# A change to a kernel

A Trainium2 kernel in Tile for eight cores. Each change is traced through the code before it is run; then its result is given, and at the end why.

## The inputs

From the reference program:

~~~python
kernel_name = 'mk_seq_preln_d1_jaxref_r8_752ed8'
~~~

The reference program's inputs, by name, type and shape, before any split over the cores:

~~~text
L0_attn_x: bfloat16 [8, 512, 128]
L0_attn_W_spec: bfloat16 [128, 128]
L0_attn_W_decay: bfloat16 [128, 64]
L0_attn_b_decay: bfloat16 [64]
L0_attn_freqs: bfloat16 [64]
L0_attn_W_out: bfloat16 [128, 128]
L0_ffn_w_q: bfloat16 [128, 2048]
L0_ffn_bn_gamma: bfloat16 [2048]
L0_ffn_bn_beta: bfloat16 [2048]
L0_ffn_keys: bfloat16 [8, 32, 2, 128]
L0_ffn_down_embed: bfloat16 [1024, 128]
L0_ffn_up_embed: bfloat16 [1024, 128]
~~~

## The kernel

This version passes the check below. Lines that stand in the diff are not repeated here, as marked.

~~~python
import math
from contextlib import ExitStack
from concourse import mybir
A = mybir.AluOpType
AF = mybir.ActivationFunctionType
AX = mybir.AxisListType
f32 = mybir.dt.float32
f16 = mybir.dt.float16
bf = mybir.dt.bfloat16
i32 = mybir.dt.int32
MAGIC = 12582912.0
def input_shard_spec():
    return {"L0_attn_x": (("core_a", "core_b", "hbm"), None, None)}
def kernel(tc, ins, outs):
    nc = tc.nc
    V, G, S, T = nc.vector, nc.gpsimd, nc.scalar, nc.tensor
    out = outs[0]
    groups = [list(range(8))]
    with tc.sbuf_pool(name="sb", bufs=1) as p, tc.sbuf_pool(name="wk", bufs=4) as wk, \
            tc.psum_pool(name="ps", bufs=1) as pp:
        def mm(name):
            return pp.tile([128, 512], f32, name=name, tag="mm", bufs=6)
        def tr(name, shape):
# ... lines 24 to 31 stand in the diff
            ld(fr[i * 64:i * 64 + 64, :], ins["L0_attn_freqs"].rearrange("(f o) -> f o", o=1))
        wsp = p.tile([128, 128], bf, name="wsp")
        ld(wsp[:], ins["L0_attn_W_spec"][:, :])
        wdc = p.tile([128, 64], bf, name="wdc")
        ld(wdc[:], ins["L0_attn_W_decay"][:, :])
        for i in range(2):
            ld(bd[i * 64:i * 64 + 64, :], ins["L0_attn_b_decay"].rearrange("(f o) -> f o", o=1))
        wq = p.tile([128, 2048], bf, name="wq")
        ld(wq[:], ins["L0_ffn_w_q"][:, :])
        wo = p.tile([128, 128], bf, name="wo")
        ld(wo[:], ins["L0_attn_W_out"][:, :])
        wos = p.tile([128, 128], bf, name="wos")
        ld(wos[0:64, :], ins["L0_attn_W_out"][64:128, :])
        ld(wos[64:128, :], ins["L0_attn_W_out"][0:64, :])
        ky = p.tile([128, 4, 128], bf, name="ky")
        ld(ky[:], ins["L0_ffn_keys"].rearrange("h k e d -> (h k e) d").rearrange("(q p) d -> p q d", p=128))
        dn = p.tile([128, 8, 128], bf, name="dn")
        ld(dn[:], ins["L0_ffn_down_embed"].rearrange("(q p) d -> p q d", p=128))
        gb = p.tile([32, 128], bf, name="gb")
        ld(gb[0:16, :], ins["L0_ffn_bn_gamma"].rearrange("(c p) -> c p", p=128))
        ld(gb[16:32, :], ins["L0_ffn_bn_beta"].rearrange("(c p) -> c p", p=128))
# ... lines 53 to 66 stand in the diff
            pid_i = p.tile([128, 128], i32, name="pid_i")
            G.iota(pid_i[:], [[1, 128]], base=0, channel_multiplier=-1)
            mhalf = p.tile([128, 2], f32, name="mhalf")
            G.memset(mhalf[:], -0.5)
            sgn = p.tile([128, 1], f32, name="sgn")
            G.memset(sgn[0:64, :], -sc2)
            G.memset(sgn[64:128, :], sc2)
            hpi = p.tile([128, 1], f32, name="hpi")
            G.memset(hpi[:], 0.5 * math.pi)
            ones_bf = p.tile([128, 1], bf, name="ones_bf")
# ... lines 77 to 143 stand in the diff
                us = mm(f"uss{c}")
                T.matmul(us[0:64, 0:256], lhsT=wsp[:, 64:128], rhs=xT1[c][:], start=True, stop=True)
                T.matmul(us[64:128, 0:256], lhsT=wsp[:, 0:64], rhs=xT1[c][:], start=True, stop=True)
                uu = mm(f"ups{c}")
                T.matmul(uu[:, 0:256], lhsT=wsp[:], rhs=xT1[c][:], start=True, stop=True)
                dd_ = mm(f"dps{c}")
                for i in range(2):
                    T.matmul(dd_[i * 64:i * 64 + 64, 0:256], lhsT=wdc[:], rhs=xT1[c][:], start=True, stop=True)
                ups.append(uu)
                uss.append(us)
                dps.append(dd_)
                th.append(p.tile([128, 256], f32, name=f"th{c}"))
# ... lines 156 to 166 stand in the diff
            y1 = [p.tile([128, 256], bf, name=f"y1{c}") for c in range(2)]
# ... lines 168 to 180 stand in the diff
                for c in range(4):
                    T.transpose(tw[:, c, :], wq[:, (b * 4 + c) * 128:(b * 4 + c) * 128 + 128], ident[:])
                S.copy(wqT[:, b * 4:b * 4 + 4, :], tw[:])
            prep_wq(0)
            prep_wq(1)
            readout(0)
            V.tensor_tensor_scan(gg[:, sl[1]], dec[1][:], m1[1][:], gg[:, 255:256], A.mult, A.add)
# ... lines 188 to 220 stand in the diff
            for k in range(4):
                T.matmul(tps[k][:], lhsT=csb[:, 0:128], rhs=wq[:, k * 512:k * 512 + 512], start=True, stop=True)
            for c in range(16):
                T.matmul(sps[:, c:c + 1], lhsT=wq[:, c * 128:c * 128 + 128], rhs=csb[:, 128:129], start=True, stop=True, skip_group_check=True)
            for k in range(4):
                ks_ = slice(k * 512, k * 512 + 512)
                if k % 2 == 1:
                    tsb = p.tile([128, 512], bf, name=f"tsb{k}")
                    S.copy(tsb[:], tps[k][:])
                    V.tensor_tensor(prod[:, ks_], tsb[:], wq[:, ks_], A.mult)
                else:
# ... lines 232 to 253 stand in the diff
            V.tensor_tensor(ms[:], mu, mu, A.mult)
            var = p.tile([128, 16], f32, name="var")
            V.tensor_tensor(var[:], tot[:, 16:32], ms[:], A.subtract)
            V.tensor_scalar(var[:], var[:], 0.0, None, A.max)
            lv = p.tile([128, 16], f32, name="lv")
# ... lines 259 to 315 stand in the diff
                m8 = wk.tile([128, 16, 8], f32, name="m8")
# ... lines 317 to 335 stand in the diff
                    V.max(v8[:, h, :], cs[:, h, :])
                src = wk.tile([128, 3, 64], f16, name="src")
                v8i = v8[:].bitcast(i32).rearrange("p a b -> p (a b)")
# ... lines 339 to 406 stand in the diff
~~~

## The check

Each version is built for the chip and then run in the instruction-level simulator with its race detector on. The run must end, and the outputs must be finite and agree with the reference within bounds. A version can fail by a data race, a semaphore race, a deadlock, NaN or inf, wrong values, a read of memory that it has not written, or a refusal by the build. The simulator fills memory that was never written with NaN and refuses most reads of bytes that still belong to an earlier tile. Tile gives a tile its slot at its first write; tiles of one tag take their slots in the order in which the code first writes them, while other ready work may be reordered; a deadlock over slots is found when the kernel is built. The race detector takes semaphore waits and drains, with what follows from them, as order. Queue order serves between TensorE's matmuls and transposes, except in the row-tile case below; on another engine it does not order a compute instruction's write after an earlier compute instruction's read, whatever the distance. It also counts as data races, when nothing orders them, two engines on one PSUM bank and 32-partition quadrant, reads included; two matmuls from different row tiles of one tiling mode into one bank and quadrant; and two Pool instructions in which different Q7 cores both read or both write the same 16 partitions, the cores being counted from each operand's start partition. A wait on an engine's compute instruction covers its earlier compute instructions. Most reads of SBUF or PSUM bytes last written under another tensor's name are refused, padding included.

## Change 1, to the kernel above

~~~diff
--- before.py
+++ after.py
@@ -24,8 +24,9 @@
             return pp.tile(shape, bf, name=name, tag="tr", bufs=2)
         def ld(dst, src):
             nc.sync.dma_start(out=dst, in_=src)
-        x_sb = p.tile([128, 4, 128], bf, name="x_sb")
-        ld(x_sb[:], ins["L0_attn_x"][0].rearrange("(t p) d -> p t d", p=128))
+        x_sb = p.tile([128, 2, 2, 128], bf, name="x_sb")
+        for c in range(2):
+            ld(x_sb[:, c, :, :], ins["L0_attn_x"][0, c * 256:c * 256 + 256, :].rearrange("(p i) d -> p i d", i=2))
         fr = p.tile([128, 1], bf, name="fr")
         bd = p.tile([128, 1], bf, name="bd")
         for i in range(2):
@@ -53,14 +54,14 @@
         up = p.tile([128, 16, 128], bf, name="up")
         for i in range(2):
             ld(up[i * 64:i * 64 + 64, :, :], ins["L0_ffn_up_embed"].rearrange("(a b) d -> a b d", b=16))
-        every = p.tile([128, 8, 32], f32, name="every")
-        mine = p.tile([128, 32], f32, name="mine")
-        eo = [p.tile([128, 8, 128], bf, name=f"eo{t}") for t in range(4)]
-        mo = [p.tile([128, 128], bf, name=f"mo{t}") for t in range(4)]
+        every = p.tile([128, 8, 33], f32, name="every")
+        mine = p.tile([128, 33], f32, name="mine")
+        eo = [p.tile([64, 8, 256], bf, name=f"eo{t}") for t in range(4)]
+        mo = [p.tile([64, 256], bf, name=f"mo{t}") for t in range(4)]
         ET = mybir.EngineType
         sc2 = 2.0 * math.pi * (1.0 - 1e-6)
-        with tc.collective(replica_groups=groups, shared_outs=[every[:]] + [e[:] for e in eo], sems=5) as cc, ExitStack() as order:
-            order.enter_context(tc.manual_schedule(engines={ET.PE, ET.Activation, ET.DVE, ET.Pool}))
+        with tc.collective(replica_groups=groups, shared_outs=[every[:]] + [e[:] for e in eo], sems=5) as cc, \
+                tc.manual_schedule(engines={ET.PE, ET.Activation, ET.DVE, ET.Pool}):
             S.preload_act_table_set("silu_and_others")
             ti = p.tile([128, 512], i32, name="ti")
             G.iota(ti[:], [[1, 512]], base=0, channel_multiplier=0)
@@ -77,67 +78,55 @@
             G.memset(ones_bf[:], 1.0)
             eps = p.tile([128, 1], f32, name="eps")
             G.memset(eps[:], 1e-5)
-            one1 = p.tile([1, 128], bf, name="one1")
-            G.memset(one1[:], 1.0)
             ident = p.tile([128, 128], bf, name="ident")
             V.tensor_scalar(ident[:], pid_i[:], 0, None, A.is_equal)
-            def ln_stats(src, name, c):
+            def ln_stats(src, name, c, on_pool):
                 st = p.tile([128, 2, 6], f32, name=name + f"st{c}")
                 mv = p.tile([128, 2, 2], f32, name=name + f"mv{c}")
                 for i in range(2):
                     V.bn_stats(st[:, i, :], src(2 * c + i))
                 for i in range(2):
                     V.bn_aggr(mv[:, i, :], st[:, i, :])
+                rs = p.tile([128, 2], f32, name=name + f"rs{c}")
                 ve = p.tile([128, 2], f32, name=name + f"ve{c}")
-                V.tensor_scalar(ve[:], mv[:, :, 1], 1e-5, None, A.add)
-                rs = p.tile([128, 2], f32, name=name + f"rs{c}")
-                G.tensor_tensor(rs[:], ve[:], mhalf[:], A.pow)
+                if on_pool:
+                    V.tensor_scalar(ve[:], mv[:, :, 1], 1e-5, None, A.add)
+                    G.tensor_tensor(rs[:], ve[:], mhalf[:], A.pow)
+                else:
+                    S.activation(ve[:], mv[:, :, 1], AF.Ln, bias=eps[:, 0:1])
+                    S.activation(rs[:], ve[:], AF.Exp, scale=-0.5)
                 return mv, rs
             def ln_apply(dst, src, mr, c):
                 for i in range(2):
                     V.tensor_scalar(dst(2 * c + i), src(2 * c + i), mr[0][:, i, 0:1], mr[1][:, i:i + 1], A.subtract, A.mult)
             def xt(t):
-                return x_sb[:, t, :]
+                return x_sb[:, t // 2, t % 2, :]
             xn1 = p.tile([128, 4, 128], bf, name="xn1")
             def xn1t(t):
                 return xn1[:, t, :]
-            l1 = [ln_stats(xt, "l1", 0)]
+            l1 = [ln_stats(xt, "l1", c, True) for c in range(2)]
             frf = p.tile([128, 1], f32, name="frf")
             V.tensor_scalar(frf[:], fr[:], 0.1, 1.0 / (2.0 * math.pi), A.mult, A.mult)
             cyc = p.tile([128, 512], f32, name="cyc")
             S.activation(cyc[:], ti[:], AF.Copy, scale=frf[:, 0:1])
-            l1.append(ln_stats(xt, "l1", 1))
+            tp1 = [tr(f"tp1{c}", [128, 2, 128]) for c in range(2)]
+            xT1 = [p.tile([128, 256], bf, name=f"xT1{c}") for c in range(2)]
+            for c in range(2):
+                ln_apply(xn1t, xt, l1[c], c)
+                for i in range(2):
+                    T.transpose(tp1[c][:, i, :], xn1[:, 2 * c + i, :], ident[:])
+                S.copy(xT1[c][:].rearrange("d (p i) -> d i p", i=2), tp1[c][:])
             rnd = p.tile([128, 512], f32, name="rnd")
             V.tensor_scalar(rnd[:], cyc[:], MAGIC, None, A.add)
             nr = p.tile([128, 512], f32, name="nr")
             V.scalar_tensor_tensor(nr[:], rnd[:], MAGIC, cyc[:], A.subtract, A.subtract)
-            Sn = p.tile([128, 512], bf, name="Sn")
-            S.activation(Sn[:], nr[:], AF.Sin, scale=sgn[:, 0:1])
-            tp1 = [tr(f"tp1{c}", [128, 2, 128]) for c in range(2)]
-            xT1 = [p.tile([128, 256], bf, name=f"xT1{c}") for c in range(2)]
-            for c in range(2):
-                ln_apply(xn1t, xt, l1[c], c)
-                for i in range(2):
-                    T.transpose(tp1[c][:, i, :], xn1[:, 2 * c + i, :], ident[:])
             ab = p.tile([128, 512], f32, name="ab")
             V.tensor_scalar(ab[:].bitcast(i32), nr[:].bitcast(i32), 0x7FFFFFFF, None, A.bitwise_and)
-            S.copy(xT1[0][:], tp1[0][:].rearrange("p a b -> p (a b)"))
-            Cc = p.tile([128, 512], bf, name="Cc")
-            S.activation(Cc[:], ab[:], AF.Sin, scale=-sc2, bias=hpi[:, 0:1])
-            V.tensor_copy(xT1[1][:], tp1[1][:].rearrange("p a b -> p (a b)"))
             bdf = p.tile([128, 1], f32, name="bdf")
             V.tensor_scalar(bdf[:], bd[:], 0.5, None, A.mult)
-            kidx = p.tile([128, 16, 32], i32, name="kidx")
-            G.iota(kidx[:], [[0, 16], [1, 32]], base=0, channel_multiplier=0)
-            io64i = p.tile([128, 64, 2], i32, name="io64i")
-            G.iota(io64i[:], [[1, 64], [0, 2]], base=0, channel_multiplier=0)
-            io64 = p.tile([128, 64, 2], f16, name="io64")
-            G.tensor_copy(io64[:], io64i[:])
-            ident16 = p.tile([128, 128], f16, name="ident16")
-            G.tensor_copy(ident16[:], ident[:])
-            xn2 = p.tile([128, 4, 129], bf, name="xn2")
-            G.memset(xn2[:, :, 128:129], 1.0)
             gg = p.tile([128, 512], bf, name="gg")
+            Sn = p.tile([128, 512], bf, name="Sn")
+            Cc = p.tile([128, 512], bf, name="Cc")
             ups, uss, dps, m1, m2, th, dec = [], [], [], [], [], [], []
             sl = [slice(0, 256), slice(256, 512)]
             for c in range(2):
@@ -156,11 +145,17 @@
                 dec.append(p.tile([128, 256], f32, name=f"dec{c}"))
                 m1.append(p.tile([128, 256], bf, name=f"m1{c}"))
                 m2.append(p.tile([128, 256], bf, name=f"m2{c}"))
+                S.activation(Sn[:, sl[c]], nr[:, sl[c]], AF.Sin, scale=sgn[:, 0:1])
+                S.activation(Cc[:, sl[c]], ab[:, sl[c]], AF.Sin, scale=-sc2, bias=hpi[:, 0:1])
                 S.activation(th[c][:], dd_[:, 0:256], AF.Tanh, scale=0.5, bias=bdf[:, 0:1])
+            S.preload_act_table_set("natural_log_exp_and_others")
             for c in range(2):
                 V.tensor_tensor(m2[c][:], uss[c][:, 0:256], Sn[:, sl[c]], A.mult)
                 V.tensor_tensor(m1[c][:], ups[c][:, 0:256], Cc[:, sl[c]], A.mult)
-                V.tensor_scalar(dec[c][:], th[c][:], 0.5, 0.5, A.mult, A.add)
+                if c == 0:
+                    V.tensor_scalar(dec[c][:], th[c][:], 0.5, 0.5, A.mult, A.add)
+                else:
+                    G.tensor_scalar(dec[c][:], th[c][:], 0.5, 0.5, A.mult, A.add)
                 V.tensor_tensor(m1[c][:], m1[c][:], m2[c][:], A.add)
                 if c == 0:
                     V.tensor_tensor_scan(gg[:, sl[0]], dec[0][:], m1[0][:], 0.0, A.mult, A.add)
@@ -168,13 +163,17 @@
             y2 = [p.tile([128, 256], bf, name=f"y2{c}") for c in range(2)]
             aps = [mm(f"aps{c}") for c in range(2)]
             def readout(c):
+                for h in range(2):
+                    for r in range(2):
+                        hh = slice(h * 64, h * 64 + 64)
+                        T.matmul(aps[c][r * 64:r * 64 + 64, h * 128:h * 128 + 128], lhsT=ident[hh, hh], rhs=x_sb[hh, c, r, :],
+                                 start=True, stop=False, skip_group_check=True)
                 V.tensor_tensor(y1[c][:], gg[:, sl[c]], Cc[:, sl[c]], A.mult)
                 V.tensor_tensor(y2[c][:], gg[:, sl[c]], Sn[:, sl[c]], A.mult)
-                for i in range(2):
-                    o = aps[c][:, i * 128:i * 128 + 128]
-                    T.matmul(o, lhsT=ident[:], rhs=x_sb[:, 2 * c + i, :], start=True, stop=False)
-                    T.matmul(o, lhsT=y1[c][:, i * 128:i * 128 + 128], rhs=wo[:], start=False, stop=False)
-                    T.matmul(o, lhsT=y2[c][:, i * 128:i * 128 + 128], rhs=wos[:], start=False, stop=True)
+                for h in range(2):
+                    for y, w in ((y1, wo), (y2, wos)):
+                        T.matmul(aps[c][:, h * 128:h * 128 + 128], lhsT=y[c][:, h * 128:h * 128 + 128].rearrange("f (s r) -> f r s", r=2),
+                                 rhs=w[:], start=False, stop=(w is wos), skip_group_check=True)
             wqT = p.tile([128, 16, 128], bf, name="wqT")
             def prep_wq(b):
                 tw = tr(f"tw{b}", [128, 4, 128])
@@ -188,33 +187,46 @@
             prep_wq(2)
             readout(1)
             prep_wq(3)
+            kidx = p.tile([128, 16, 32], i32, name="kidx")
+            G.iota(kidx[:], [[0, 16], [1, 32]], base=0, channel_multiplier=0)
+            io64i = p.tile([128, 64, 2], i32, name="io64i")
+            G.iota(io64i[:], [[1, 64], [0, 2]], base=0, channel_multiplier=0)
+            io64 = p.tile([128, 64, 2], f16, name="io64")
+            G.tensor_copy(io64[:], io64i[:])
+            identr = p.tile([128, 64], f16, name="identr")
+            G.tensor_copy(identr[0:64, :], ident[0:64, 0:64])
+            G.tensor_copy(identr[64:128, 0:32], ident[64:128, 96:128])
+            G.tensor_copy(identr[64:128, 32:64], ident[64:128, 64:96])
+            xn2 = p.tile([128, 4, 129], bf, name="xn2")
+            G.memset(xn2[:, :, 128:129], 1.0)
+            one33 = p.tile([33, 128], bf, name="one33")
+            G.memset(one33[:], 1.0)
+            bhl = p.tile([33, 512], bf, name="bhl")
+            G.memset(bhl[:], 0.0)
+            gbt = p.tile([128, 32], bf, name="gbt")
+            def at(t):
+                return aps[t // 2][:, t % 2 * 128:t % 2 * 128 + 128]
+            def xn2t(t):
+                return xn2[:, t, 0:128]
+            xT2 = p.tile([128, 512], bf, name="xT2")
+            cps = mm("cps")
+            l2 = [ln_stats(at, "l2", c, False) for c in range(2)]
             kT = p.tile([128, 16, 32], bf, name="kT")
             tk = tr("tk", [128, 4, 128])
             for q in range(4):
                 T.transpose(tk[:, q, :], ky[:, q, :], ident[:])
             for e in range(2):
                 S.copy(kT[:, e * 8:e * 8 + 8, :], tk[:].rearrange("p q (h k e) -> p (q h) k e", h=2, e=2)[:, :, :, e])
-            def at(t):
-                return aps[t // 2][:, t % 2 * 128:t % 2 * 128 + 128]
-            def xn2t(t):
-                return xn2[:, t, 0:128]
-            xT2 = p.tile([128, 512], bf, name="xT2")
-            cps = mm("cps")
-            l2 = [ln_stats(at, "l2", c) for c in range(2)]
-            dT = p.tile([128, 8, 128], bf, name="dT")
-            for b in range(2):
-                td = tr(f"td{b}", [128, 4, 128])
-                for c in range(4):
-                    T.transpose(td[:, c, :], dn[:, b * 4 + c, :], ident[:])
-                S.copy(dT[:, b * 4:b * 4 + 4, :], td[:])
-            dTj = dT[:].rearrange("p q r -> p (q r)").rearrange("p (a b) -> p b a", b=16)
-            S.preload_act_table_set("natural_log_exp_and_others")
+            tg = tr("tg", [128, 32])
+            T.transpose(tg[:], gb[:], ident[0:32, 0:32])
             for c in range(2):
                 ln_apply(xn2t, at, l2[c], c)
                 for t in (2 * c, 2 * c + 1):
                     T.matmul(cps[:, 0:129], lhsT=xn2[:, t, 0:128], rhs=xn2[:, t, :], start=(t == 0), stop=(t == 3))
             csb = p.tile([128, 129], bf, name="csb")
             V.tensor_copy(csb[:], cps[:, 0:129])
+            V.tensor_scalar(mine[:, 32:33], cps[:, 128:129], 1.0 / 4096, None, A.mult)
+            V.tensor_copy(gbt[:], tg[:])
             prod = p.tile([128, 2048], bf, name="prod")
             tps = [mm(f"tps{k}") for k in range(4)]
             sps = mm("sps")
@@ -232,22 +244,30 @@
                     V.tensor_tensor(prod[:, ks_], tps[k][:], wq[:, ks_], A.mult)
                 for c in range(4 * k, 4 * k + 4):
                     T.matmul(sps[:, 16 + c:17 + c], lhsT=prod[:, c * 128:c * 128 + 128], rhs=ones_bf[:], start=True, stop=True, skip_group_check=True)
-            V.tensor_scalar(mine[:], sps[:, 0:32], 1.0 / 4096, None, A.mult)
+            V.tensor_scalar(mine[:, 0:32], sps[:, 0:32], 1.0 / 4096, None, A.mult)
             cc.remote_dma_broadcast_einops(every[:], mine[:], remote_sem=cc.sems[0], repeat="R p f -> S p R f")
             for c in range(2):
                 tp = tr(f"tp2{c}", [128, 2, 128])
                 for i in range(2):
                     T.transpose(tp[:, i, :], xn2[:, 2 * c + i, 0:128], ident[:])
                 S.copy(xT2[:, c * 256:c * 256 + 256], tp[:].rearrange("p a b -> p (a b)"))
-            gbt = p.tile([128, 32], f32, name="gbt")
-            tg = tr("tg", [128, 32])
-            T.transpose(tg[:], gb[:], ident[0:32, 0:32])
-            V.tensor_copy(gbt[:], tg[:])
+            bps = mm("bps")
+            for c in range(16):
+                T.matmul(bps[0:33, c * 32:c * 32 + 32], lhsT=gbt[:, 16 + c:17 + c].broadcast_to([128, 33]), rhs=kT[:, c, :],
+                         start=True, stop=True, skip_group_check=True)
+            bt = p.tile([33, 512], bf, name="bt")
+            S.copy(bt[:], bps[0:33, :])
+            S.copy(bhl[0:1, :], bps[0:1, :])
+            V.tensor_tensor(bhl[32:33, :], bps[32:33, :], bt[32:33, :], A.subtract)
             x1 = p.tile([128, 4, 128], f32, name="x1")
-            for c in range(2):
-                V.tensor_copy(x1[:, 2 * c:2 * c + 2, :].rearrange("p a b -> p (a b)"), aps[c][:, 0:256])
+            S.copy(x1[:, 0:2, :].rearrange("p a b -> p (a b)"), aps[0][:, 0:256])
+            sims = []
+            for t in range(4):
+                sim = mm(f"sim{t}")
+                T.matmul(sim[:], lhsT=one33[:], rhs=bhl[:], start=True, stop=False, skip_group_check=True)
+                sims.append(sim)
             cc.wait_inc(cc.sems[0], 16, acquire=[every[:]])
-            tot = p.tile([128, 32], f32, name="tot")
+            tot = p.tile([128, 33], f32, name="tot")
             V.tensor_reduce(tot[:], every[:].rearrange("p r f -> p f r"), AX.X, A.add)
             mu = tot[:, 0:16]
             ms = p.tile([128, 16], f32, name="ms")
@@ -259,57 +279,48 @@
             S.activation(lv[:], var[:], AF.Ln, bias=eps[:, 0:1])
             rstd = p.tile([128, 16], f32, name="rstd")
             S.activation(rstd[:], lv[:], AF.Exp, scale=-0.5)
+            xTc = p.tile([128, 512], bf, name="xTc")
+            V.tensor_scalar(xTc[:], xT2[:], tot[:, 32:33], None, A.subtract)
             scl = p.tile([128, 16], f32, name="scl")
             V.tensor_tensor(scl[:], rstd[:], gbt[:, 0:16], A.mult)
             ks = [p.tile([128, 8, 32], bf, name=f"ks{i}") for i in range(2)]
+            Msb = [p.tile([128, 256], bf, name=f"Msb{i}") for i in range(2)]
             for i in range(2):
                 V.tensor_tensor(ks[i][:], kT[:, i * 8:i * 8 + 8, :], scl[:, i * 8:i * 8 + 8].unsqueeze(2).broadcast_to([128, 8, 32]), A.mult)
-            msc = p.tile([128, 16], f32, name="msc")
-            G.tensor_tensor(msc[:], mu, scl[:], A.mult)
-            sh = p.tile([128, 16], bf, name="sh")
-            G.tensor_tensor(sh[:], gbt[:, 16:32], msc[:], A.subtract)
-            Msb = [p.tile([128, 256], bf, name=f"Msb{i}") for i in range(2)]
             for i in range(2):
-                mps = mm(f"mps{i}")
+                mps = pp.tile([128, 512], f32, name=f"mps{i}", tag="tr", bufs=2)
                 for c in range(8):
                     T.matmul(mps[:, c * 32:c * 32 + 32], lhsT=wqT[:, i * 8 + c, :], rhs=ks[i][:, c, :], start=True, stop=True, skip_group_check=True)
                 if i == 0:
                     S.copy(Msb[i][:], mps[:, 0:256])
                 else:
                     V.tensor_copy(Msb[i][:], mps[:, 0:256])
-            bps = mm("bps")
-            for c in range(16):
-                T.matmul(bps[0:1, c * 32:c * 32 + 32], lhsT=sh[:, c:c + 1], rhs=kT[:, c, :], start=True, stop=True, skip_group_check=True)
-            bhi = p.tile([1, 512], bf, name="bhi")
-            S.copy(bhi[:], bps[0:1, :])
-            blo = p.tile([1, 512], bf, name="blo")
-            V.tensor_tensor(blo[:], bps[0:1, :], bhi[:], A.subtract)
-            last_front = S.preload_act_table_set("gelu_apprx_tanh_and_others")
-            order.close()
-            sims = []
             for t in range(4):
-                sim = mm(f"sim{t}")
-                xt = xT2[:, t * 128:t * 128 + 128]
-                for i in range(2):
-                    o = sim[:, i * 256:i * 256 + 256]
-                    T.matmul(o, lhsT=xt, rhs=Msb[i][:], start=True, stop=False, skip_group_check=True)
-                    T.matmul(o, lhsT=one1[:], rhs=bhi[:, i * 256:i * 256 + 256], start=False, stop=False, skip_group_check=True)
-                    T.matmul(o, lhsT=one1[:], rhs=blo[:, i * 256:i * 256 + 256], start=False, stop=True, skip_group_check=True)
-                sims.append(sim)
+                for i in range(2):
+                    T.matmul(sims[t][:, i * 256:i * 256 + 256], lhsT=xTc[:, t * 128:t * 128 + 128], rhs=Msb[i][:], start=False, stop=True, skip_group_check=True)
+            dT = p.tile([128, 8, 128], bf, name="dT")
+            dTj = dT[:].rearrange("p q r -> p (q r)").rearrange("p (a b) -> p b a", b=16)
             Gt = p.tile([128, 16, 256], bf, name="Gt")
-            last_gelu = None
-            for b in range(8):
-                gps = mm(f"gps{b}")
-                for jj in range(2):
-                    for r in range(2):
-                        T.matmul(gps[r * 64:r * 64 + 64, jj * 256:jj * 256 + 256].rearrange("p (t s) -> p t s", t=4),
-                                 lhsT=dTj[:, b * 2 + jj, :], rhs=xT2[:].rearrange("p (t r s) -> p r t s", t=4, r=2)[:, r, :, :],
-                                 start=True, stop=True, skip_group_check=True)
-                with tc.issue_after(last_front.ins):
-                    last_gelu = S.activation(Gt[:, b * 2:b * 2 + 2, :].rearrange("p a b -> p (a b)"), gps[:], AF.Gelu_apprx_tanh)
-            with tc.issue_after(last_gelu.ins):
+            def gelus():
+                for b in range(2):
+                    td = tr(f"td{b}", [128, 4, 128])
+                    for c in range(4):
+                        T.transpose(td[:, c, :], dn[:, b * 4 + c, :], ident[:])
+                    S.copy(dT[:, b * 4:b * 4 + 4, :], td[:])
+                S.preload_act_table_set("gelu_apprx_tanh_and_others")
+                for b in range(8):
+                    gps = pp.tile([128, 512], f32, name=f"gps{b}", tag="tr", bufs=2)
+                    for jj in range(2):
+                        for r in range(2):
+                            T.matmul(gps[r * 64:r * 64 + 64, jj * 256:jj * 256 + 256].rearrange("p (t s) -> p t s", t=4),
+                                     lhsT=dTj[:, b * 2 + jj, :], rhs=xT2[:].rearrange("p (t r s) -> p r t s", t=4, r=2)[:, r, :, :],
+                                     start=True, stop=True, skip_group_check=True)
+                    S.activation(Gt[:, b * 2:b * 2 + 2, :].rearrange("p a b -> p (a b)"), gps[:], AF.Gelu_apprx_tanh)
                 S.preload_act_table_set("exp_and_others")
-            def topk(t):
+                S.copy(x1[:, 2:4, :].rearrange("p a b -> p (a b)"), aps[1][:, 0:256])
+            st = [dict() for _ in range(4)]
+            def keys(t):
+                d = st[t]
                 pk = wk.tile([128, 512], f32, name="pk")
                 V.scalar_tensor_tensor(pk[:].bitcast(i32), sims[t][:].bitcast(i32), -32,
                                        kidx[:].rearrange("p a b -> p (a b)"), A.bitwise_and, A.bitwise_or)
@@ -317,19 +328,25 @@
                 for c in range(16):
                     V.max(m8[:, c, :], pk[:, c * 32:c * 32 + 32])
                 m8i = m8[:].bitcast(i32)
-                X, Y = m8[:, 0:8, :], m8[:, 8:16, :]
                 xi = wk.tile([128, 8, 8], i32, name="xi")
                 V.tensor_scalar(xi[:], m8i[:, 0:8, :], 31, 5, A.bitwise_and, A.logical_shift_left)
                 yi = wk.tile([128, 8, 8], i32, name="yi")
                 V.tensor_scalar(yi[:], m8i[:, 8:16, :], 31, None, A.bitwise_and)
                 cs = wk.tile([128, 8, 24], f32, name="cs")
                 ci = wk.tile([128, 8, 24], i32, name="ci")
-                for dst, a, b in ((cs, X, Y), (ci, xi[:], yi[:])):
+                d.update(m8=m8, xi=xi, yi=yi, cs=cs, ci=ci)
+            def cands(t):
+                d = st[t]
+                X, Y = d["m8"][:, 0:8, :], d["m8"][:, 8:16, :]
+                for dst, a, b in ((d["cs"], X, Y), (d["ci"], d["xi"][:], d["yi"][:])):
                     G.tensor_tensor(dst[:, :, 0:8], a[:, :, 0:1].broadcast_to([128, 8, 8]), b, A.add)
                     G.tensor_tensor(dst[:, :, 8:20].rearrange("p h (a b) -> p h a b", a=3),
                                     a[:, :, 1:4].unsqueeze(3).broadcast_to([128, 8, 3, 4]),
                                     b[:, :, 0:4].unsqueeze(2).broadcast_to([128, 8, 3, 4]), A.add)
                     G.tensor_tensor(dst[:, :, 20:24], a[:, :, 4:8], b[:, :, 0:1].broadcast_to([128, 8, 4]), A.add)
+            def best(t):
+                d = st[t]
+                cs, ci = d["cs"], d["ci"]
                 V.scalar_tensor_tensor(cs[:].bitcast(i32), cs[:].bitcast(i32), -1024, ci[:], A.bitwise_and, A.bitwise_or)
                 v8 = wk.tile([128, 8, 8], f32, name="v8")
                 for h in range(8):
@@ -339,68 +356,119 @@
                 ei = wk.tile([128, 2, 64], i32, name="ei")
                 V.tensor_scalar(ei[:, 0, :], v8i, 4, 63, A.logical_shift_right, A.bitwise_and)
                 V.tensor_scalar(ei[:, 1, :], v8i, 15, None, A.bitwise_and)
-                G.tensor_copy(src[:, 0:2, :], ei[:])
                 dd = wk.tile([128, 8, 8], f32, name="dd")
                 G.tensor_tensor(dd[:], v8[:], v8[:, :, 0:1].broadcast_to([128, 8, 8]), A.subtract)
+                G.tensor_copy(src[:, 0:2, :], ei[:])
                 ee = wk.tile([128, 8, 8], f32, name="ee")
                 S.activation(ee[:], dd[:], AF.Exp)
+                d.update(src=src, ee=ee)
+            def weights(t):
+                d = st[t]
+                src, ee = d["src"], d["ee"]
                 zz = wk.tile([128, 8], f32, name="zz")
                 V.tensor_reduce(zz[:], ee[:], AX.X, A.add)
                 rz = wk.tile([128, 8], f32, name="rz")
                 V.reciprocal(rz[:], zz[:])
                 G.tensor_tensor(src[:, 2, :].rearrange("p (a b) -> p a b", a=8), ee[:], rz[:].unsqueeze(2).broadcast_to([128, 8, 8]), A.mult)
-                trp = pp.tile([128, 3, 64], f16, name="trp", tag="tr", bufs=2)
+                trp = pp.tile([128, 3, 64], f32, name="trp", tag="tr", bufs=2)
                 for k in range(3):
                     for r in range(2):
                         rr = slice(r * 64, r * 64 + 64)
-                        T.transpose(trp[rr, k, :], src[rr, k, :], ident16[rr, rr])
+                        T.matmul(trp[rr, k, :], lhsT=src[rr, k, :], rhs=identr[rr, :], start=True, stop=True, skip_group_check=True)
                 kk = wk.tile([128, 3, 64], f16, name="kk")
                 S.copy(kk[:], trp[:])
-                return kk
-            def onehot(kk):
-                Aw = wk.tile([128, 32, 64, 2], f16, name="Aw")
-                Bw = wk.tile([128, 32, 16, 2], f16, name="Bw")
+                d.update(kk=kk, Aw=wk.tile([128, 32, 64, 2], f16, name="Aw", bufs=2), Bw=wk.tile([128, 32, 16, 2], f16, name="Bw", bufs=2))
+            def onehot(t, hf):
+                d = st[t]
+                h = slice(hf * 16, hf * 16 + 16)
+                Aw, Bw = d["Aw"], d["Bw"]
                 io_a = io64[:].unsqueeze(1)
                 def bc(k, n):
-                    return kk[:, k, :].rearrange("p (s o) -> p s o", o=2).unsqueeze(2).broadcast_to([128, 32, n, 2])
-                V.tensor_tensor(Bw[:], bc(1, 16), io_a[:, :, 0:16, :].broadcast_to([128, 32, 16, 2]), A.is_equal)
-                G.tensor_tensor(Bw[:], Bw[:], bc(2, 16), A.mult)
-                V.tensor_tensor(Aw[:], bc(0, 64), io_a.broadcast_to([128, 32, 64, 2]), A.is_equal)
-                return Aw, Bw
-            def experts(t, Aw, Bw):
-                W = [mm(f"W{t}{b}") for b in range(2)]
-                Wv = [w[:].rearrange("p (j s) -> p j s", j=16) for w in W]
-                for ph in range(2):
-                    for s in range(32):
-                        for r in range(2):
-                            b = ph ^ r
-                            slot = b * 32 + s
-                            rr = slice(r * 64, r * 64 + 64)
-                            T.matmul(Wv[b][rr, :, s], lhsT=Aw[rr, slot // 2, :, slot % 2],
-                                     rhs=Bw[rr, slot // 2, :, slot % 2], start=True, stop=True, skip_group_check=True)
-                Vt = wk.tile([128, 16, 64], bf, name="Vt")
-                for b in range(2):
-                    ws = wk.tile([128, 16, 32], bf, name="ws")
-                    S.copy(ws[:], Wv[b])
-                    V.tensor_tensor(Vt[:, :, b * 32:b * 32 + 32], ws[:], Gt[:, :, t * 64 + b * 32:t * 64 + b * 32 + 32], A.mult)
-                ops = mm(f"ops{t}")
+                    return d["kk"][:, k, :].rearrange("p (s o) -> p s o", o=2)[:, h, :].unsqueeze(2).broadcast_to([128, 16, n, 2])
+                V.tensor_tensor(Bw[:, h], bc(1, 16), io_a[:, :, 0:16, :].broadcast_to([128, 16, 16, 2]), A.is_equal)
+                G.tensor_tensor(Bw[:, h], Bw[:, h], bc(2, 16), A.mult)
+                V.tensor_tensor(Aw[:, h], bc(0, 64), io_a.broadcast_to([128, 16, 64, 2]), A.is_equal)
+            def scatter(t, hf):
+                d = st[t]
+                if hf == 0:
+                    d["W"] = [mm(f"W{t}{b}") for b in range(2)]
+                for s in range(32):
+                    f = hf * 32 + s
+                    for r in range(2):
+                        rr = slice(r * 64, r * 64 + 64)
+                        T.matmul(d["W"][hf ^ r][:].rearrange("p (j s) -> p j s", j=16)[rr, :, s], lhsT=d["Aw"][rr, f // 2, :, f % 2],
+                                 rhs=d["Bw"][rr, f // 2, :, f % 2], start=True, stop=True, skip_group_check=True)
+            def evac(t):
+                d = st[t]
+                d["Vt"] = wk.tile([128, 16, 64], bf, name="Vt", bufs=2)
+                d["ws"] = [wk.tile([128, 16, 32], bf, name=f"ws{b}", bufs=2) for b in range(2)]
+                for b in range(2 if t < 3 else 1):
+                    S.copy(d["ws"][b][:], d["W"][b][:].rearrange("p (j s) -> p j s", j=16))
+            def value(t):
+                d = st[t]
+                for b in (1, 0):
+                    src = d["ws"][b][:] if t < 3 or b == 0 else d["W"][b][:].rearrange("p (j s) -> p j s", j=16)
+                    V.tensor_tensor(d["Vt"][:, :, b * 32:b * 32 + 32], src, Gt[:, :, t * 64 + b * 32:t * 64 + b * 32 + 32], A.mult)
+            def final(t):
+                d = st[t]
+                d["ops"] = mm(f"ops{t}")
                 for j in range(16):
                     for r in range(2):
                         rr = slice(r * 64, r * 64 + 64)
-                        T.matmul(ops[rr, 0:128], lhsT=Vt[rr, j, :], rhs=up[rr, j, :], start=(j == 0), stop=(j == 15), skip_group_check=True)
-                V.tensor_tensor(mo[t][:], ops[:, 0:128], x1[:, t, :], A.add)
+                        T.matmul(d["ops"][rr, 0:128], lhsT=d["Vt"][rr, j, :], rhs=up[rr, j, :], start=(j == 0), stop=(j == 15), skip_group_check=True)
+            def send(t):
+                for r in range(2):
+                    rr = slice(r * 64, r * 64 + 64)
+                    V.tensor_tensor(mo[t][:, r * 128:r * 128 + 128], st[t]["ops"][rr, 0:128], x1[rr, t, :], A.add)
                 cc.remote_dma_broadcast_einops(eo[t][:], mo[t][:], remote_sem=cc.sems[1 + t], repeat="R p f -> S p R f")
                 cc.wait_inc(cc.sems[1 + t], 16, acquire=[eo[t][:]])
-                nc.sync.dma_start(out=out[:, t * 128:t * 128 + 128, :].rearrange("r p d -> p r d"), in_=eo[t][:])
-            kk0 = topk(0)
-            kk1 = topk(1)
-            oh0 = onehot(kk0)
-            kk2 = topk(2)
-            experts(0, *oh0)
-            oh1 = onehot(kk1)
-            kk3 = topk(3)
-            experts(1, *oh1)
-            oh2 = onehot(kk2)
-            experts(2, *oh2)
-            oh3 = onehot(kk3)
-            experts(3, *oh3)
+                nc.sync.dma_start(out=out[:, t * 128:t * 128 + 128, :].rearrange("R (s r) d -> s R (r d)", r=2), in_=eo[t][:])
+            gelus()
+            keys(0)
+            cands(0)
+            keys(1)
+            cands(1)
+            best(0)
+            keys(2)
+            weights(0)
+            cands(2)
+            best(1)
+            onehot(0, 0)
+            scatter(0, 0)
+            weights(1)
+            onehot(0, 1)
+            scatter(0, 1)
+            keys(3)
+            evac(0)
+            best(2)
+            cands(3)
+            onehot(1, 0)
+            scatter(1, 0)
+            weights(2)
+            onehot(1, 1)
+            scatter(1, 1)
+            value(0)
+            final(0)
+            best(3)
+            evac(1)
+            onehot(2, 0)
+            scatter(2, 0)
+            weights(3)
+            onehot(2, 1)
+            scatter(2, 1)
+            send(0)
+            value(1)
+            final(1)
+            evac(2)
+            onehot(3, 0)
+            scatter(3, 0)
+            onehot(3, 1)
+            scatter(3, 1)
+            send(1)
+            value(2)
+            final(2)
+            evac(3)
+            send(2)
+            value(3)
+            final(3)
+            send(3)
~~~

### Trace

**Step 1. Hunks in order.**
- `x_sb` becomes [128,2,2,128], so token 256c+2p+i sits at partition p.
- `every`/`mine` widen to 33 columns. `eo`/`mo` become 64-partition tiles, and the schedule context changes.
- `ln_stats` gains `on_pool`. `xT1` is written by a strided copy. The Sin work is split by c.
- `dec[1]` moves to Pool. `readout` gets 64-row identity matmuls with four starts per bank.
- Constants move later. `identr`, `one33`, `bhl` and `gbt` in bf16 are new. `tg` moves earlier.
- The mean goes into column 32 of `mine`. `bps` has 33 rows, and `sims` are opened with K=33.
- `mps` and `gps` move to tag "tr", and `xTc` is new.
- The top-k and scatter code is cut into stages, and the sends write [64,256].

**Step 2. Token layout.** `ld(x_sb[:, c, :, :], ...rearrange("(p i) d -> p i d", i=2))` puts token 256c+2p+i at [p,c,i]. The transpose output is written through `xT1[c][:].rearrange("d (p i) -> d i p", i=2)`, so column 2p+i receives transpose i, column p. Does the scan then see time order? Yes: column 2p+i is token 2p+i of chunk c.

In `readout`, `lhsT=...rearrange("f (s r) -> f r s", r=2)` over columns h*128.. sends token 128h+2s+r to output row 64r+s. The identity matmul takes `x_sb[hh, c, r, :]` at row 64h+s, which is token 2(64h+s)+r = 128h+2s+r. The two agree, so the indexing closes.

**Step 3. `readout`, row tiles.** For c=0 the emitted order is:
- h=0, r=0: `ident[0:64,0:64]`, K rows 0–63, output `aps[0][0:64, 0:128]`.
- h=0, r=1: K rows 0–63, output `aps[0][64:128, 0:128]`.
- h=1, r=0: K rows 64–127, output `aps[0][0:64, 128:256]`.
- h=1, r=1: K rows 64–127, output `aps[0][64:128, 128:256]`.

Do two row tiles meet in one bank and quadrant? `aps[0]` is [128,512] f32, one 2 KiB bank. The first and third matmuls both write quadrants 0 and 1 of it. The first comes from the row tile at 0 and the third from the row tile at 64, both as 64×64 tiles. The second and fourth do the same in quadrants 2 and 3. Disjoint columns do not help, since the conflict is by bank and quadrant.

Is there a wait between them? Their operands are `ident` and `x_sb[:, c]`. `ident` was finished long before, and chunk c of `x_sb` is one DMA already consumed by LayerNorm. No engine reads `aps[0]` between the first and third. The only order is TensorE's queue, and by the check this does not serve across row tiles. The Trainium skill's PSUM page says that different row tiles may not access one bank at the same time, that software must synchronise them, and that such a pair raises the collision. This is a data race, and it does not depend on the schedule. c=1 repeats it in `aps[1]`.

**Step 4. `readout`, written bits.** All four identity matmuls carry `start=True`. The first sets bits in columns 0:128 of quadrants 0–1. The third clears the bits of the whole bank in those quadrants, then sets 128:256 only. The later `T.matmul(aps[c][:, 0:128], ... start=False)` with `y1` finds clear bits in columns 0:128 and overwrites, so the residual x of the h=0 tokens is lost. `y2` then adds to `y1`'s product. The PSUM page gives this rule: a second `first_mm` in a bank and quadrant makes the first group's next matmul overwrite. Values would therefore be wrong as well: 256 of the 512 tokens lose x in `x1` and in the second norm. `skip_group_check=True` removes only a check.

**Step 5. `ln_stats(at, "l2", c, False)`.** `S.activation(ve[:], mv[:, :, 1], AF.Ln, bias=eps[:, 0:1])` follows `S.preload_act_table_set("natural_log_exp_and_others")`. Then Exp with scale -0.5 gives the inverse root. `eps` is memset earlier by Pool. Operands are legal and written.

**Step 6. `identr` and `trp`.** For r=1, `identr[64:128, 0:32]` holds `ident[64:128, 96:128]`, so output columns 0:32 take source slots 32:64. In `scatter`, hf=0 with r=1 then reads those and writes `W[1]`, as `hf ^ r` says. Row tile 0 goes to output rows 0–63 and row tile 64 to rows 64–127, in `trp`, `W` and `ops` alike, so no quadrant is shared between row tiles there. These places avoid what step 3 found.

**Step 7. `bhl` and `sims`.** `G.memset(bhl[:], 0.0)` covers all 33 rows. `S.copy(bhl[0:1, :], ...)` and the DVE write of row 32 follow, so rows 1–31 are zero. `bps[0:33, ...]` is written over 512 columns before `S.copy(bt[:], bps[0:33, :])`. DVE at partition 32 reads one PSUM and one SBUF operand, both starting in the same quadrant. Each `sim` has a single start over all 512 columns, so the later `start=False` halves accumulate properly, in contrast with step 4.

**Step 8. The mean in column 32.** `mine[:, 32:33]` and `mine[:, 0:32]` are both written before the broadcast. `tot[:, 32:33]` is a [128,1] f32 scalar subtracted from `xT2`. The matching beta-only bias is `gbt[:, 16 + c:17 + c]`. Algebraically (x−mean)·M+beta·k equals the old form.

**Step 9. PSUM slots.** "mm" has six slots and "tr" two, eight banks in all. At `sims`, `aps[0]` has been copied to `x1`, and `aps[1]`, `bps` and four sims make six. W00 can take `bps`'s slot, and W01 follows the copy of `aps[1]` at the end of `gelus`. The sims are freed by `keys`. `keys(3)` comes after `scatter(0, 1)` and does not depend on it for a slot. No cycle appears.

**Step 10. Sends.** `mo[t][:, r * 128:...]` on partitions 0–63 takes `ops[rr]` from PSUM and `x1[rr]` from SBUF, giving one SBUF input. Both halves are written before the broadcast, and the output view "R (s r) d -> s R (r d)" matches row 64r+s. This closes.

**Step 11. Weighing.** Two faults stand, both in `readout`. The row-tile pair of step 3 is unordered on every schedule and is met as the matmuls run. The lost residual of step 4 is also certain, but appears only at the comparison of outputs. The forecast is that the race detector reports the data race in `aps[0]` first.

Verdict before the run: it fails with a data race (chance of passing: 4 in 100).

### Result

The version was refused by the build.

~~~text
AssertionError: matmul: the stationary operand (lhsT) lowers to [[256, 128], [1, 2], [2, 64]], which must be a [K, M] pattern with exactly one free dimension (got 3 dims including the partition dim); slice or rearrange lhsT so its free dims merge (the compiler back end: "RHS AP can only have one free dimension")
~~~

## Trying a fix

The build refuses `readout`'s `y` matmul. Its lhsT is a 128-column slice viewed "f (s r) -> f r s": row step 256 over 128 partitions, then [1, 2] for r and [2, 64] for s. These two free dims cannot merge, and a stationary operand may have only one. The change's new token layout introduced this view. Taking one r at a time leaves [2, 64], whose 64 columns go to rows 64r to 64r+63. Permuting the writes of `y1` and `y2` would also do, but this stays in the matmul loop. The same loop holds steps 3 and 4's faults. Full-K `ident[:, hh]` against `x_sb[:, c, r, :]` removes the row tiles, and finishing each h before the next start keeps its sum. Other printed lhsT views have one free dimension.

~~~diff
--- before.py
+++ after.py
@@ -164,15 +164,14 @@
             aps = [mm(f"aps{c}") for c in range(2)]
             def readout(c):
-                for h in range(2):
-                    for r in range(2):
-                        hh = slice(h * 64, h * 64 + 64)
-                        T.matmul(aps[c][r * 64:r * 64 + 64, h * 128:h * 128 + 128], lhsT=ident[hh, hh], rhs=x_sb[hh, c, r, :],
-                                 start=True, stop=False, skip_group_check=True)
                 V.tensor_tensor(y1[c][:], gg[:, sl[c]], Cc[:, sl[c]], A.mult)
                 V.tensor_tensor(y2[c][:], gg[:, sl[c]], Sn[:, sl[c]], A.mult)
                 for h in range(2):
-                    for y, w in ((y1, wo), (y2, wos)):
-                        T.matmul(aps[c][:, h * 128:h * 128 + 128], lhsT=y[c][:, h * 128:h * 128 + 128].rearrange("f (s r) -> f r s", r=2),
-                                 rhs=w[:], start=False, stop=(w is wos), skip_group_check=True)
+                    hh = slice(h * 64, h * 64 + 64)
+                    for r in range(2):
+                        o = aps[c][r * 64:r * 64 + 64, h * 128:h * 128 + 128]
+                        T.matmul(o, lhsT=ident[:, hh], rhs=x_sb[:, c, r, :], start=True, stop=False, skip_group_check=True)
+                        for y, w in ((y1, wo), (y2, wos)):
+                            T.matmul(o, lhsT=y[c][:, h * 128:h * 128 + 128].rearrange("f (s r) -> f r s", r=2)[:, r, :],
+                                     rhs=w[:], start=False, stop=(w is wos), skip_group_check=True)
             wqT = p.tile([128, 16, 128], bf, name="wqT")
             def prep_wq(b):
~~~

Every lhsT in `readout` now has one free dimension of 64 columns. All twelve matmuls per chunk use K=128, so no row tiles meet in `aps[c]`. Each start clears only its own two quadrants, after the earlier h group there has finished. Matmuls rise from eight to twelve per chunk, with no new tile. The main risk is a second fault in the rest of the large change, such as slots, the 33-row bias or the sends, which the build refusal hid. Chance of passing: 62 in 100.

The patched version passed the check.

The run confirms that the patched version builds and passes, though it was not run on a chip. The patch cures the fault for the check. It gives up issuing a chunk's four identity matmuls ahead of its gate products: three now queue behind `y` matmuls. "The same loop holds steps 3 and 4's faults" is inexact, as the failing version's identity matmuls stood in a loop of their own. No run built a version that had those two faults, so it is not shown by a run that either would have failed the check, nor that the full-K identity matmuls and the new order were needed to pass.

## Why change 1 failed

The deciding rule comes from the message: a stationary operand must be a [K, M] pattern with exactly one free dimension. Before the change, `lhsT=y1[c][:, i * 128:i * 128 + 128]` was a plain slice of 128 adjacent columns and so kept to it. The moving operand is treated otherwise: `xT2[:].rearrange("p (t r s) -> p r t s", t=4, r=2)[:, r, :, :]` keeps two free dims and passes.

On a chip. The build refuses this version, so no program exists and nothing reaches a chip.

The trace in hindsight. Step 2 has the token order right but missed the fault. It quoted the offending `rearrange("f (s r) -> f r s", r=2)`, checked only which token reaches which row, and went on without asking whether the strided view was a legal stationary operand. Step 4 came back to the `y1` matmul itself without asking this.

The faults in steps 3 and 4 would come later, and no run reported either. By the Trainium skill's PSUM page both arguments hold: row tiles on K rows 0–63 and 64–127 met in one bank and its quadrants, and the h=1 `start=True` cleared the bits of h=0's unfinished group. The patched version has neither: its identity matmuls span all 128 rows, and h=0's matmuls all come before h=1's first start. Step 11's forecast that the race is reported first is false, because the build refuses before any matmul runs.

To carry over. When a change gives a matmul's lhsT a new view, write out its steps and counts and check that the free dims merge into one. Do this before checking token order or PSUM hazards, since the builder refuses first.
